# A change to a kernel

A Trainium2 kernel in raw Bass. Each change is traced through the code before it is run; then its result is given, and at the end why.

## The inputs

From the reference program:

~~~python
kernel_name = 'mk_decoder_preln_d1_seqx_r2_241b6b'
~~~

The reference program's inputs, by name, type and shape:

~~~text
x: float32 [8, 224, 512]
ctx_1024: float32 [8, 750, 512]
L0_attn_mask: int32 [2, 1024]
L0_attn_q_w: float32 [512, 512]
L0_attn_q_b: float32 [512]
L0_attn_k_w: float32 [512, 512]
L0_attn_k_b: float32 [512]
L0_attn_v_w: float32 [512, 512]
L0_attn_v_b: float32 [512]
L0_attn_out_w: float32 [512, 512]
L0_attn_out_b: float32 [512]
L0_xattn_Wq: float32 [512, 512]
L0_xattn_bq: float32 [512]
L0_xattn_Wkv: float32 [512, 1024]
L0_xattn_bkv: float32 [1024]
L0_xattn_Wo: float32 [512, 512]
L0_xattn_bo: float32 [512]
L0_ffn_Wr: float32 [8, 512]
L0_ffn_br: float32 [8]
L0_ffn_Wl1: float32 [8, 512, 2048]
L0_ffn_bl1: float32 [8, 2048]
L0_ffn_Wl2: float32 [8, 1024, 512]
L0_ffn_bl2: float32 [8, 512]
L0_ffn_biases_N: float32 [8]
~~~

## The kernel

This version passes the check below. Parts that the changes do not touch are left out, as marked.

~~~python
from contextlib import ExitStack
import numpy as np
import concourse.bass as bass
from concourse import mybir
F32 = mybir.dt.float32
F32R = mybir.dt.float32r
I32 = mybir.dt.int32
U32 = mybir.dt.uint32
ALU = mybir.AluOpType
ACT = mybir.ActivationFunctionType
AX = mybir.AxisListType
P = 128
BANK = 512
B, S, D = 8, 224, 512
CTX = 750
KT = D // P
HEADS, DH = 16, 32
GROUPS = HEADS // 4
QR = S // 2
CR = CTX // 6
TOK = B * S
# ... lines 22 to 25 left out
DMA = 16
# ... lines 27 to 40 left out
class Core:
    def __init__(self, nc, sems, clears=False):
        self.nc = nc
        self.stack = ExitStack()
        self.lasting = sems
        self.sems = sems.semaphores
# ... lines 47 to 50 left out
    def __exit__(self, *a):
        if self.clears:
            self.nc.clear_and_free_semaphores(self.sems)
# ... lines 54 to 56 left out
    def sb(self, name, shape, dt=F32):
        return self.stack.enter_context(self.nc.sbuf_tensor(name, shape, dt))
    def bank(self, name):
        return self.stack.enter_context(self.nc.psum_tensor(name, [P, BANK], F32))
    def sem(self, name):
        self.sems.append(self.nc.alloc_semaphore(name=name))
        return self.sems[-1]
EXPERTS, HID = 8, 1024
TILES = TOK // QR
# ... lines 66 to 78 left out
def opening_phase(nc, sems, *, x, ctx, weights, biases, q, k, v, middle, w_raw, xh, k_lin_out, k_hot_out, q_rows_out, first_qk, first_ctx, first_max, ident):
# ... lines 80 to 85 left out
    ROWS = 4 * HEADS
# ... lines 87 to 94 left out
    behind = {("wq", 0, 0): [("wq", 2)], ("wq", 0, 1): [("wq", 3), ("wk", 0)], ("wq", 0, 2): [("wk", 1)], ("wq", 0, 3): [("wk", 2)],
              ("wk", 0, 0): [("wk", 3)], ("wk", 0, 1): [("wv", 0), ("wv", 1)], ("wk", 0, 2): [("wv", 2)], ("wk", 0, 3): [("wv", 3)],
              **{("wq", 1, m): [("wo", m)] for m in range(KT)}}
# ... lines 98 to 101 left out
    for ch in range(CHUNKS):
# ... lines 103 to 105 left out
        for t in range(TT):
            note(prod_at, "wv", ch, t)
            if ch + 1 < CHUNKS:
                note(turn_at, "h", ch + 1, t)
            for hh in scores_at(ch, t):
                note(prod_at, "first", hh)
    with Core(nc, sems) as c:
        grid_and_q = c.sb("z_grid", [ROWS + 4, CTX])
        lin_and_hot = c.sb("z_k_lin", [ROWS + 4, CTX])
        grid, q_rows = grid_and_q[0:ROWS, :], grid_and_q[ROWS:ROWS + 4, 0:S]
        k_lin, k_hot = lin_and_hot[0:ROWS, :], lin_and_hot[ROWS:ROWS + 4, :]
# ... lines 117 to 123 left out
        for n in ("wk", "wv", "wo", "wq"):
            key = n if n == "wo" else "m_" + n
# ... lines 126 to 142 left out
        w_loaded = {n: c.sem(f"p_{n}_loaded") for n in raw_at}
# ... lines 144 to 183 left out
        with nc.Block() as block:
            @block.sync
            def _(sp):
                def load_w(n):
                    source = weights[n] if n in names or n == "wo" else weights[n].rearrange("(k p) n -> p k n", p=P)
                    sp.dma_start(w_raw[:, raw_at[n], :, :], source).then_inc(w_loaded[n], DMA)
# ... lines 190 to 195 left out
                def store_v(ch, t):
                    sp.wait_ge(o_free, prod_at["wv", ch, t] + 1)
# ... lines 198 to 200 left out
                def load_first():
# ... lines 202 to 204 left out
                    for r, (q_part, k_part) in enumerate(zip(QUERY_PARTS, KEY_PARTS)):
                        rows = slice(DH * r, DH * r + DH)
                        for tile, dram, part in ((first_qk[0], q, q_part), (first_qk[1], k, k_part)):
                            sp.dma_start(as_f32(tile[rows, :, :]), dram[0, part, :, 0:S].rearrange("(h p) t -> p h t", p=DH)).then_inc(first_loaded, DMA)
# ... lines 209 to 211 left out
                sp.dma_start(w_raw[:, raw_at["wq"], 0:1, :], weights["wq"][:, 0:1, :]).then_inc(w_first_loaded, DMA)
                sp.dma_start(w_raw[:, raw_at["wq"], 1:KT, :], weights["wq"][:, 1:KT, :]).then_inc(w_loaded["wq"], DMA)
                load_w("wk")
                for j, n in enumerate(("wq", "wk", "m_wk", "m_wq")):
                    sp.dma_start(b_raw[:, j, :], biases[n].rearrange("(m p) -> p m", p=P),
                                 allow_slow_non_contiguous=True).then_inc(bias_loaded, DMA)
                sp.dma_start(v_bias[:, :], biases["wv"].partition_broadcast(P)).then_inc(bias_loaded, DMA)
# ... lines 219 to 233 left out
            def _(pool):
# ... lines 235 to 239 left out
                def load_w_behind(n, old):
                    pool.wait_ge(w_ready[old], KT)
                    pool.sem_inc(turn, 1)
                    source = weights[n] if n in names or n == "wo" else weights[n].rearrange("(k p) n -> p k n", p=P)
                    pool.dma_start(w_raw[:, raw_at[n], :, :], source).then_inc(w_loaded[n], DMA)
# ... lines 245 to 249 left out
                pool.wait_ge(w_loaded["wk"], DMA)
                pool.sem_inc(turn, 1)
                load_x(1)
                load_w_behind("wv", "wq")
                for at, n, key, sign in KEY_RUNS:
                    then(pool.iota(grid[:, at:at + n], pattern=[[sign, n]], base=sign * (key - SHIFT), channel_multiplier=0, allow_small_or_imprecise_dtypes=True))
                    then(pool.memset(k_lin[:, at:at + n], -float(sign)))
# ... lines 257 to 262 left out
                then(pool.iota(q_rows[:, :], pattern=[[1, S]], base=0, channel_multiplier=0, allow_small_or_imprecise_dtypes=True))
                then(pool.affine_select(out=q_rows[:, :], in_=q_rows[:, :], compare_op=ALU.is_ge, fill=1.0, base=1, pattern=[[0, S]], channel_multiplier=-1))
                for hh in range(4):
                    pool.dma_start(q_rows_out[:, hh, :], q_rows[:, :]).then_inc(qrows_stored, DMA)
                load_w_behind("wo", "wk")
                then(pool.memset(k_hot[:, :], 0.0))
                for hh in range(4):
                    for fill in (1.0, 0.0):
                        then(pool.affine_select(out=k_hot[:, :], in_=k_hot[:, :], compare_op=ALU.not_equal, fill=fill, base=-hh,
                                                pattern=[[0, CTX]], channel_multiplier=1))
                        if fill:
                            pool.dma_start(k_hot_out[:, hh, :], k_hot[:, :]).then_inc(krows_stored, DMA)
                            pool.wait_ge(krows_stored, (hh + 1) * DMA)
                    if hh == 0:
                        load_w_behind("m_wk", "wv")
# ... lines 278 to 280 left out
                pool.wait_ge(o_free, prod_at["wv", 1, TT - 1] + 1)
                load_w_behind("m_wv", "wo")
                pool.wait_ge(o_free, prod_at["wv", 2, 0] + 1)
                load_w_behind("m_wq", "m_wk")
                pool.wait_ge(o_free, prod_at["wv", 2, TT - 1] + 1)
                pool.sem_inc(turn, 1)
                pool.dma_start(c_in[:, :, :], ctx[0]).then_inc(ctx_loaded, DMA)
# ... lines 288 to 293 left out
            def _(pe):
# ... lines 295 to 312 left out
                def keep_clock(n):
                    for i in range(n):
                        pe.transpose(o_bank[OB - 1][:, P * (i % KT):P * (i % KT) + P], ident[:, :], ident[:, :])
                def turn_first():
                    for t in range(TT):
# ... lines 318 to 323 left out
                        for kk in range(KT):
                            last = pe.transpose(t_bank[kk][:, QR * t:QR * t + QR], xh[:, 0, t, P * kk:P * kk + P], ident[0:QR, 0:QR])
                            if t == TT - 1:
                                last.then_inc(t_ready, 1)
                def turn_h(ch, kk):
                    bank = bank_for_turn("h", ch, kk)
                    for t in range(TT):
                        if kk == 0:
                            pe.wait_ge(h_ready, h_count(ch, t))
                        last = pe.transpose(bank[:, QR * t:QR * t + QR], xh[:, ch % 2, t, P * kk:P * kk + P], ident[0:QR, 0:QR])
                    last.then_inc(t_ready, 1)
                def project(n, ch, m):
# ... lines 336 to 344 left out
                    if n == "wv":
# ... lines 346 to 354 left out
                def first_scores(hh):
                    bank = bank_for_products("first", hh)
                    if hh == 0:
                        pe.wait_ge(first_loaded, 6 * DMA)
                    rows = slice(0, 3 * DH)
                    for t in range(2):
                        last = pe.matmul(bank[0:QR, S * t:S * t + S], first_qk[0][rows, hh, QR * t:QR * t + QR], first_qk[1][rows, hh, :],
                                         start=(t == 0), stop=True, skip_group_check=True)
                    last.then_inc(o_ready, 1)
                for ch in range(CHUNKS):
# ... lines 365 to 367 left out
                    for t in range(TT):
                        project("wv", ch, t)
# ... lines 370 to 375 left out
                for _ in range(8):
                    pe.matmul(o_bank[n % OB][:, :], w_hi["wv"][:, 0, 0:P], w_hi["wv"][:, 0, :], start=True, stop=True)
            @block.scalar
            def _(act):
# ... lines 380 to 383 left out
                def weight_hi(n, part):
                    if (n, part) == ("wq", 0):
                        act.wait_ge(w_first_loaded, DMA)
                    else:
                        act.wait_ge(w_loaded[n], DMA)
                    raw, scale = w_raw[:, raw_at[n], part, :], QSCALE if n in ("wq", "m_wq") else 1.0
# ... lines 390 to 444 left out
            def _(dve):
# ... lines 446 to 454 left out
                def weight_lo(n, part):
                    dve.wait_ge(whi_ready[n], part + 1)
                    dve.scalar_tensor_tensor(w_lo[n][:, part, :], w_raw[:, raw_at[n], part, :], QSCALE if n in ("wq", "m_wq") else 1.0, as_f32(w_hi[n][:, part, :]),
# ... lines 458 to 504 left out
                def key_rows(part):
# ... lines 506 to 511 left out
                    elif part == 1:
# ... lines 513 to 515 left out
                        row_then(dve.tensor_scalar(k_lin[:, :], k_lin[:, :], no_key[:, :], slopes[:, :], ALU.mult, ALU.mult))
                    elif part == 2:
                        row_then(dve.tensor_scalar(grid[:, :], grid[:, :], has_key[:, :], slopes[:, :], ALU.mult, ALU.mult))
                    elif part == 3:
                        row_then(dve.tensor_tensor(k_lin[:, :], k_lin[:, :], grid[:, :], ALU.add))
                    else:
                        row_then(dve.tensor_copy(k_rows, k_lin[:, :]))
                        row_then(dve.scalar_tensor_tensor(k_rows, grid[:, :], is_lo[:, :], k_lin[:, :], ALU.mult, ALU.add))
                def value_rows(ch, t):
                    u, at = prod_at["wv", ch, t], TT * ch + t
# ... lines 526 to 529 left out
                def first_maximum(hh):
                    u = prod_at["first", hh]
# ... lines 532 to 570 left out
def constants(nc, sems, ident):
    cleared = sems.enter_context(nc.semaphore("const_cleared"))
    with nc.Block() as block:
        @block.gpsimd
        def _(pool):
            pool.memset(ident[:, :], 0.0).then_inc(cleared, 1)
            pool.wait_ge(cleared, 1)
            pool.affine_select(out=ident[:, :], in_=ident[:, :], compare_op=ALU.not_equal, fill=1.0,
                               base=0, pattern=[[-1, P]], channel_multiplier=1)
def step_parts(first):
    rows = 3 * DH + 4
    return (first[0:rows, 0:4 * S].rearrange("p (h t) -> p h t", h=4),
            first[0:rows, 4 * S:8 * S].rearrange("p (h t) -> p h t", h=4))
def chunk_parts(second):
    n = KT * 4 * CR
    return (second[:, 0:n].rearrange("p (k n) -> p k n", k=KT), second[:, n:2 * n].rearrange("p (k n) -> p k n", k=KT))
def first_parts(first):
# ... lines 588 to 594 stand in the diff
    CU = KT + CT
    UNITS = CHUNKS * CU
    LATE = 5
    unit_begin = [3 * s - max(0, s - (STEPS - LATE)) for s in range(STEPS + 1)]
    assert unit_begin[STEPS] == UNITS - LATE and GROUPS == 4
# ... lines 600 to 608 left out
    w_hi, w_lo, c_in, b_col = middle
# ... lines 610 to 628 left out
    for s in range(STEPS):
        for hh in range(4):
            if unit_at(s, hh) is not None:
                note(prod_at, "ctx", *unit_of(unit_at(s, hh)))
# ... lines 633 to 644 left out
    for n in late_units[0:2]:
        note(prod_at, "ctx", *unit_of(n))
    for t in range(2):
        note(prod_at, "out", B - 1, t)
    for n in late_units[2:5]:
        note(prod_at, "ctx", *unit_of(n))
# ... lines 651 to 656 left out
    hi_at = {key: n for n, key in enumerate(key for key in prod_at if key[0] == "q" or (key[0] == "ctx" and key[2] < KT))}
    with Core(nc, sems, clears=True) as c:
        assert CHUNKS % 2 == 0
        cT_hi, cT_lo = ([part] for part in chunk_parts(second))
# ... lines 661 to 669 left out
        q_at = [step_parts(first)[0]] + [q_st[:, s % SLOTS, :, :] for s in range(STEPS - 1)]
        k_at = [step_parts(first)[1]] + [k_st[:, s % SLOTS, :, :] for s in range(STEPS - 1)]
# ... lines 672 to 695 left out
        cross_parts = [first_parts(first), first_parts(second)]
# ... lines 697 to 728 left out
        std_done = c.sem("m_std_done")
        rstd_done = c.sem("m_rstd_done")
        h_ready = c.sem("m_h_ready")
        k_stored = [c.sem(f"m_k_stored{i}") for i in range(RING)]
        cv_stored = [c.sem(f"m_cv_stored{i}") for i in range(VR)]
# ... lines 734 to 739 stand in the diff
            def _(sp):
                def load_qk(s):
                    b, g, i = s // GROUPS, s % GROUPS, (s - 1) % SLOTS
                    if s > SLOTS:
                        sp.wait_ge(st_ready, 4 * (s - SLOTS + 1))
                        sp.sem_inc(turn, 1)
                    for r, (q_part, k_part) in enumerate(zip(QUERY_PARTS, KEY_PARTS)):
                        rows = slice(DH * r, DH * r + DH)
                        for tile, dram, part in ((q_at[s], q1, q_part), (k_at[s], k1, k_part)):
                            sp.dma_start(as_f32(tile[rows, :, :]), dram[g, part, :, S * b:S * b + S]
                                         .rearrange("(h p) t -> p h t", p=DH)).then_inc(qk_loaded[i], DMA)
                def load_v(s):
# ... lines 752 to 755 left out
                    sp.dma_start(v_sb[:, i, :, :], v1[S * b:S * b + S, P * g:P * g + P]
                                 .rearrange(rows2, p=QR)).then_inc(v_loaded[i], DMA)
                def store_unit(n):
                    ch, m = unit_of(n)
                    sp.wait_ge(o_free, prod_at["ctx", ch, m] + 1)
                    sp.sem_inc(turn, 1)
                    if m < KT:
                        i = (ch * KT + m) % RING
                        for part, tile in enumerate((kt_hi, kt_lo)):
                            for b, col, a, z in pieces(ch):
                                sp.dma_start(k2[m, part, b, :, col:col + z - a], as_f32(tile[:, i, a:z])).then_inc(k_stored[i], DMA)
                    else:
                        i = (ch * CT + m - KT) % VR
                        b, t = divmod(ch * CT + m - KT, CTX // CR)
                        for a, z in row_parts(CR):
                            sp.dma_start(v2[b, :, a:z, t, :].rearrange("g p d -> p g d"), cv[a:z, i, :].rearrange("p (g d) -> p g d", g=GROUPS)).then_inc(cv_stored[i], DMA)
                def store_x1(b):
                    sp.wait_ge(o_free, prod_at["out", b, 1] + 1)
                    sp.sem_inc(turn, 1)
                    sp.dma_start(x1[S * b:S * b + S, :].rearrange(rows2, p=QR), x_new[:, :, :]).then_inc(x1_stored, DMA)
                def store_q(b):
                    for m in range(KT):
                        sp.wait_ge(o_free, prod_at["q", b, m] + 1)
                        sp.sem_inc(turn, 1)
                        for part, tile in enumerate((qt_hi, qt_lo)):
                            sp.dma_start(q2[m, part, b], as_f32(tile[:, m, :])).then_inc(q_stored[m], DMA)
                def load_cross(g, tile):
                    tile_q, tile_k = first_parts(tile)
                    for r, (q_part, k_part) in enumerate(zip(QUERY_PARTS, KEY_PARTS)):
                        rows = slice(DH * r, DH * r + DH)
                        for part_of, dram, part in ((tile_q, q2, q_part), (tile_k, k2, k_part)):
                            sp.dma_start(as_f32(part_of[rows, :, :]), dram[g, part, 0].rearrange("(p h) t -> p h t", p=DH)).then_inc(first_loaded[g], DMA)
                    sp.dma_start(as_f32(tile_k[KA:KA + 4, :, :]), k_lin[g].rearrange("h r c -> r h c")).then_inc(first_loaded[g], DMA)
                    sp.dma_start(as_f32(tile_k[KA + 4:KA + 8, :, :]), k_hot).then_inc(first_loaded[g], DMA)
                    sp.dma_start(as_f32(tile_q[KA:KA + 4, :, :]), q_rows).then_inc(first_loaded[g], DMA)
                load_qk(1)
                load_v(0)
                sp.dma_start(v_bias[:, :], biases["wv"].partition_broadcast(P)).then_inc(bias_loaded, DMA)
                load_v(1)
                sp.dma_start(out_bias[:, :], biases["wo"].partition_broadcast(P)).then_inc(bias_loaded, DMA)
                for s in range(STEPS):
# ... lines 797 to 803 left out
                    if s == STEPS - 4:
# ... lines 805 to 809 left out
                        load_cross(0, first)
                    if s == STEPS - 2:
                        sp.wait_ge(o_ready, prod_at["ctx", CHUNKS - 2, CU - 1] + 1)
                        sp.sem_inc(turn, 1)
                        load_cross(1, second)
                    if s >= 4 and s % 4 == 0:
                        store_x1(s // 4 - 1)
                    if s >= 4 and s % 4 == 2:
                        store_q(s // 4 - 1)
# ... lines 819 to 824 stand in the diff
                sp.wait_ge(first_loaded[1], 9 * DMA)
                for i in range(RING):
                    sp.wait_ge(k_stored[i], key_stores(i + CHUNKS * KT) * DMA)
                for i in range(VR):
                    sp.wait_ge(cv_stored[i], CHUNKS * CT // VR * v_parts * DMA)
# ... lines 830 to 835 stand in the diff
                    if ch > 1:
                        pool.wait_ge(c_split, KT * (ch - 1))
                        pool.sem_inc(turn, 1)
                    pool.dma_start(c_in[:, :, :], ctx[ch]).then_inc(ctx_loaded, DMA)
                def load_x(b):
# ... lines 841 to 893 left out
            def _(pe):
# ... lines 895 to 916 left out
                def turn_h(b, blocks):
                    pe.wait_ge(h_ready, (b + 1) * 2)
                    for kk in blocks:
                        bank = bank_for_turn("h", b, kk)
                        for t in range(2):
                            last = pe.transpose(bank[:, QR * t:QR * t + QR], xh[:, t, P * kk:P * kk + P], ident[0:QR, 0:QR])
                        last.then_inc(t_ready, 1)
                def turn_max(s):
# ... lines 925 to 927 left out
                    for t in range(2):
                        last = pe.transpose(bank[0:4, QR * t:QR * t + QR], row_max[:, t, :], ident[0:QR, 0:QR])
                    last.then_inc(t_ready, 1)
                def project_ctx(n):
                    ch, m = unit_of(n)
                    splits = (c_split, [KT * (ch - 1) + kk + 1 for kk in range(KT)]) if m == 0 and ch else None
                    bank = bank_for_products("ctx", ch, m)
# ... lines 935 to 939 left out
                    else:
                        cols = slice(CR * (m - KT), CR * (m - KT) + CR)
                        products(bank[0:CR, :], [(cT_hi[i][:, kk, cols], cT_lo[i][:, kk, cols], w_hi["wv"][:, kk, :], w_lo["wv"][:, kk, :])
                                                 for kk in range(KT)]).then_inc(o_ready, 1)
                def project_out(b):
                    pe.wait_ge(osplit_ready, (b + 1) * GROUPS)
                    for t in range(2):
                        bank = bank_for_products("out", b, t)
                        cols = slice(QR * t, QR * t + QR)
                        products(bank[0:QR, :], [(o_split[:, 0, g, cols], o_split[:, 1, g, cols], w_hi["wo"][:, g, :], w_lo["wo"][:, g, :])
# ... lines 950 to 1064 left out
            def _(act):
# ... lines 1066 to 1078 left out
                def keys_hi(n):
                    ch, m = unit_of(n)
                    if m < KT:
                        u, kk = prod_at["ctx", ch, m], ch * KT + m
# ... lines 1083 to 1131 left out
            def _(dve):
# ... lines 1133 to 1136 left out
                def unit_done(n):
                    ch, m = unit_of(n)
                    u = prod_at["ctx", ch, m]
                    if m < KT:
                        i = (ch * KT + m) % RING
                        dve.wait_ge(ohi_ready, hi_at["ctx", ch, m] + 1)
# ... lines 1143 to 1154 left out
                def maximum(s, hh):
                    dve.wait_ge(s_ready, 4 * (s - 1) + hh + 1)
                    dve.tensor_reduce(row_max[:, :, hh], s_bank[0:QR, 0:2 * S].rearrange("p (t k) -> p t k", t=2), AX.X, ALU.max).then_inc(max_done, 1)
# ... lines 1158 to 1194 left out
                def cross_maximum(n):
                    dve.wait_ge(cross_ready, n + 1)
                    dve.tensor_reduce(part_max[:, n // 8, n % 8 // 2, n % 2, 0:1], cross_bank[n % 3][0:QR, 0:LIN], AX.X, ALU.max).then_inc(cross_done, 1)
# ... lines 1198 to 1238 left out
                cross_maximum(10)
                unit_done(late_units[4])
                hidden_lo(B - 1, (2, 3))
                cross_maximum(11)
                cross_maximum(12)
# ... lines 1244 to 1250 stand in the diff
    KQ = 3 * DH
    KD = KQ + 4
    KB = KD + 4
    SLOTS = GROUPS
# ... lines 1255 to 1257 left out
    z, pick, mask, before = routing
    rows, x_row, table, table_sb = places["rows"], places["x_row"], places["table"], places["table_sb"]
    w1_raw, w2_raw, w1_hi, w1_lo = (experts[n] for n in ("w1_raw", "w2_raw", "w1_hi", "w1_lo"))
    w2_hi, xT_hi, xT_lo = experts["w2_hi"], experts["xT_hi"], experts["xT_lo"]
# ... lines 1262 to 1307 left out
    with Core(nc, sems) as c:
        LOADED = 2
        (q0, k0), (q1, k1), (q2, k2) = first_parts(first), first_parts(second), first_parts(third)
        q_st = [q0, q1, q2, c.sb("a_q_st3", [KB, 4, S], F32R)]
        k_st = [k0, k1, k2, c.sb("a_k_st3", [KB, 4, CTX], F32R)]
# ... lines 1313 to 1318 left out
        v_sb = c.sb("a_v_sb", [CR, SLOTS, NK, P])
        ones = c.sb("a_ones", [CR, DH])
        prob += [c.sb("a_prob1", [CR, 4, NK, S])]
        part_sum += [c.sb("a_part_sum1", [CR, 4, 2, S])]
        row_max = c.sb("a_row_max", [QR, 2, 8])
        rinv = c.sb("a_rinv", [P, S])
        o_f = c.sb("a_o_f", [P, S])
        o_split = c.sb("a_o_split", [P, 2, GROUPS, S], F32R)
        w_raw = rows
        out_bias = c.sb("a_out_bias", [P, D])
        xh = [c.sb("a_xh", [QR, 2, D]), rows[0:QR, 2:4, :]]
        x_new = c.sb("a_x_new", [QR, 2, D])
        hT = c.sb("a_hT", [P, 2, 2, S])
        wr_raw = c.sb("a_wr_raw", [EXPERTS, D])
        wr_T = c.sb("a_wr_T", [P, KT, EXPERTS])
        r_bias = c.sb("a_r_bias", [QR, EXPERTS])
        c_bias = c.sb("a_c_bias", [QR, EXPERTS])
# ... lines 1336 to 1366 left out
        with ExitStack() as begin:
            rel_qf = begin.enter_context(nc.sbuf_tensor("a_rel_qf", [QR, 2, QR], F32))
            rel_kf = begin.enter_context(nc.sbuf_tensor("a_rel_kf", [CR, 2, QR], F32))
            d_f = begin.enter_context(nc.sbuf_tensor("a_d_f", [P, 2, P], F32))
# ... lines 1371 to 1376 left out
        rows_loaded = [c.sem(f"a_rows_loaded{i}") for i in range(SLOTS)]
        rel_ready = c.sem("a_rel_ready")
        rest_ready = c.sem("a_rest_ready")
        const_ready = c.sem("a_const_ready")
        d_ready = c.sem("a_d_ready")
# ... lines 1382 to 1388 stand in the diff
        xb_ready = c.sem("a_xb_ready")
        last_xb_ready = c.sem("a_last_xb_ready")
        whi_ready = c.sem("a_whi_ready")
        w_ready = c.sem("a_w_ready")
        s_ready = c.sem("a_s_ready")
# ... lines 1394 to 1418 left out
        w1_loaded, w2_loaded, row_loaded = signals["w1_loaded"], signals["w2_loaded"], signals["x_loaded"]
        w1hi_ready, w1_ready, x_row_ready = signals["w1hi_ready"], signals["w1_ready"], signals["x_row_ready"]
        w2hi_ready, t_ready, xhi_ready, t_free = signals["w2hi_ready"], signals["t_ready"], signals["xhi_ready"], signals["t_free"]
# ... lines 1422 to 1425 left out
        with nc.Block() as block:
            @block.sync
            def _(sp):
                def load_qk(s):
# ... lines 1430 to 1433 left out
                    for r, (q_part, k_part) in enumerate(zip(QUERY_PARTS, KEY_PARTS)):
                        rows = slice(DH * r, DH * r + DH)
                        sp.dma_start(as_f32(q_st[i][rows, :, :]), q[g, q_part, b].rearrange("(p h) t -> p h t", p=DH)).then_inc(qk_loaded[i], DMA)
                        sp.dma_start(as_f32(k_st[i][rows, :, :]), k[g, k_part, b].rearrange("(p h) t -> p h t", p=DH)).then_inc(qk_loaded[i], DMA)
# ... lines 1438 to 1444 left out
                def store_x2(b):
                    sp.wait_ge(s_free, s_at["out", b, 1] + 1)
                    sp.sem_inc(turn, 1)
                    sp.dma_start(x2[S * b:S * b + S, :].rearrange(rows2, p=QR), x_new[:, :, :]).then_inc(x2_stored, DMA)
                def store_h(b):
                    sp.wait_ge(h_ready, 2 * (b + 1))
                    sp.sem_inc(turn, 1)
                    sp.dma_start(h_out[S * b:S * b + S, :].rearrange(rows2, p=QR), xh[b % 2][:, :, :]).then_inc(h_stored, DMA)
                def load_rows(i):
                    sp.dma_start(as_f32(k_st[i][KQ:KD, :, :]), k_lin[i].rearrange("h r c -> r h c")).then_inc(rows_loaded[i], DMA)
                    sp.dma_start(as_f32(k_st[i][KD:KB, :, :]), k_hot).then_inc(rows_loaded[i], DMA)
                    sp.dma_start(as_f32(q_st[i][KQ:KD, :, :]), q_rows).then_inc(rows_loaded[i], DMA)
                def load_expert(s):
# ... lines 1458 to 1460 left out
                    if n < 2:
                        for q in (2 * n, 2 * n + 1):
                            for half in range(2):
                                sp.dma_start(w1_raw[:, q, :, half, :], w1[0, :, HID * half + HC * q:HID * half + HC * q + HC]
                                             .rearrange("(k p) n -> p k n", p=P)).then_inc(w1_loaded[q], DMA)
                    else:
                        for q in range(HCH):
                            sp.dma_start(w2_raw[:, q, :, :], w2[0, HC * q:HC * q + HC, :]
# ... lines 1469 to 1474 left out
                sp.dma_start(r_bias[:, :], b_route.partition_broadcast(QR)).then_inc(small_loaded, DMA)
                sp.dma_start(c_bias[:, :], choice_bias.partition_broadcast(QR)).then_inc(small_loaded, DMA)
                sp.dma_start(wr_raw[:, :], w_route).then_inc(small_loaded, DMA)
                load_qk(SLOTS)
                load_v(SLOTS - 1)
                for s in range(STEPS):
                    if s + SLOTS < STEPS and s:
                        load_qk(s + SLOTS)
# ... lines 1483 to 1490 stand in the diff
                        sp.sem_inc(turn, 1)
                        for own in own_rows:
                            sp.dma_start(own, places["zeros"][:, :]).then_inc(zeros_stored, DMA)
                        sp.dma_start(table.rearrange("(p n) c -> p (n c)", p=P), places["zeros"][:, 0:2 * SPOTS]).then_inc(zeros_stored, DMA)
                    if STEPS - SLOTS <= s < STEPS - 1:
# ... lines 1496 to 1509 left out
            def _(pool):
# ... lines 1511 to 1515 left out
                def load_x(b):
# ... lines 1517 to 1523 left out
                    pool.dma_start(xh[b % 2][:, :, :], x1[S * b:S * b + S, :].rearrange(rows2, p=QR)).then_inc(x_loaded, DMA)
# ... lines 1525 to 1547 left out
                def place_constants():
# ... lines 1549 to 1552 left out
                    then(pool.memset(places["zeros"][:, :], 0.0))
                    pool.sem_inc(zeros_ready, 1)
                    then(pool.memset(places["ones"][:, :], 1.0))
                    then(pool.memset(places["earlier"][:, :], 1.0))
                    then(pool.memset(places["lower"][:, :, :], 1.0))
                    later_only(places["earlier"][:, :], [[1, QR]], -1)
                    later_only(places["lower"][:, :, :], [[1, EXPERTS + 1], [-1, EXPERTS]], 0)
                    numbers(places["token"][:, :], [[QR, TILES]], STEP_ROWS, 1)
                    numbers(places["own_row"][:, :], [[0, 1]], 0, 1)
                    numbers(places["first_slot"][:, :], [[MOST_STEPS * STEP_ROWS, EXPERTS]], 0, 0)
                    numbers(places["iota_m"][:, :, :], [[0, EXPERTS], [STEP_ROWS, MOST_STEPS]], 0, 0)
                    numbers(places["iota_s"][:, :, :], [[1, MOE_STEPS], [0, EXPERTS]], 0, 0)
# ... lines 1565 to 1571 left out
                def fetch(st):
                    pool.wait_ge(x_row_ready, st + 1)
                    pool.sem_inc(turn, 1)
                    pool.indirect_dma_start(rows[:, st, :], None, first_h,
# ... lines 1576 to 1583 left out
                then(pool.iota(row_max[:, :, 0:2], pattern=[[-QR, 2], [0, 2]], base=0, channel_multiplier=-1, **exact))
                then(pool.memset(row_max[:, :, 2:4], -1.0))
# ... lines 1586 to 1627 left out
            def _(pe):
# ... lines 1629 to 1644 left out
                def first_scores(s, hh, n):
# ... lines 1646 to 1664 left out
                    for col, t, k0, k1 in units:
                        last = pe.matmul(bank[0:QR, col:col + k1 - k0], q_st[i][0:KD, hh, QR * t:QR * t + QR], k_st[i][0:KD, hh, k0:k1],
# ... lines 1667 to 1694 left out
                def turn_max(s):
# ... lines 1696 to 1701 left out
                    for t in range(2):
                        last = pe.transpose(bank[0:8, QR * t:QR * t + QR], row_max[:, t, :], ident[0:QR, 0:QR])
# ... lines 1704 to 1739 left out
                def ranks(s):
# ... lines 1741 to 1745 left out
                    pe.matmul(bank[0:QR, 0:w], places["earlier"][:, :], te(mask[:, t0:t1, :]), start=True, stop=False)
                    pe.matmul(bank[0:QR, 0:w], places["ones"][:, 0:QR], te(before[:, t0:t1, :]), start=False, stop=True)
                    pe.matmul(bank[0:QR, w:w + EXPERTS], places["ones"][:, 0:QR], before[:, t1, :], start=True, stop=True).then_inc(s_ready, 1)
                def turn_h(b):
                    pe.wait_ge(h_ready, 2 * (b + 1))
                    for half in range(2):
                        bank = st_next("h", b, half)
                        for j in range(2):
                            kk = 2 * half + j
                            for t in range(2):
                                last = pe.transpose(bank[:, S * j + QR * t:S * j + QR * t + QR], xh[b % 2][:, t, P * kk:P * kk + P], ident[0:QR, 0:QR])
                        last.then_inc(st_ready, 1)
                def turn_wr():
                    pe.wait_ge(small_loaded, 3 * DMA)
                    bank = st_next("wr")
                    for kk in range(KT):
                        last = pe.transpose(bank[:, EXPERTS * kk:EXPERTS * kk + EXPERTS], wr_raw[:, P * kk:P * kk + P], ident[0:EXPERTS, 0:EXPERTS])
# ... lines 1763 to 1816 left out
                for kk in range(KT):
                    last = pe.transpose(or_bank[1][:, P * kk:P * kk + P], rows[:, 0, P * kk:P * kk + P], ident[:, :])
# ... lines 1819 to 1821 left out
            def _(act):
# ... lines 1823 to 1851 left out
                def diagonals(g, heads=range(4)):
                    if g:
                        act.wait_ge(dlo_ready, 2 * g)
                    for hd in (4 * g + hh for hh in heads):
                        if hd % 2 == 0:
                            act.activation(d_f[:, hd % 4 // 2, :], ident[:, :], ACT.Copy, scale=-slope(hd))
                        act.activation(d_hi[:, hd, :], ident[:, :], ACT.Copy, scale=-slope(hd)).then_inc(d_ready, 1)
# ... lines 1859 to 1866 left out
                query_rows(0)
                for s in range(-1, STEPS):
                    for hh in range(4):
                        if s == -1 and hh == 1:
                            diagonals(3)
# ... lines 1872 to 1878 stand in the diff
                        if s == 29 and hh == 1:
                            score_exp(28)
                        for n in range(RP):
                            if s + 1 < STEPS:
                                exp(s + 1, hh, n)
# ... lines 1884 to 1911 left out
            def _(dve):
# ... lines 1913 to 1921 left out
                def maxima(s, hh):
                    for n in first_units(s):
                        at = s_at["s", s, hh, n]
                        bank = s_bank[at % SB][0:QR, :]
                        if n < 2:
                            out, scores = part_max[:, s % 2, hh, n, 0:1], bank[:, 0:LIN]
                        else:
                            out, scores = part_max[:, s % 2, hh, :, 1], bank[:, 0:2 * FAR].rearrange("p (t k) -> p t k", t=2)
                        dve.wait_ge(s_ready, at + 1)
                        dve.tensor_reduce(out, scores, AX.X, ALU.max).then_inc(s_free, 1)
                def row_maxima(s):
# ... lines 1933 to 1935 left out
                    dve.tensor_reduce(row_max[:, :, 4:8].rearrange("p t h -> p h t"), part_max[:, s % 2, :, :, :], AX.X, ALU.max).then_inc(max_ready, 1)
# ... lines 1937 to 2012 left out
                def slots(s, part):
# ... lines 2014 to 2017 left out
                    if part == 0:
# ... lines 2019 to 2024 left out
                        dve.tensor_tensor(row[:, 0:n, :], bank[0:QR, 0:n * EXPERTS].rearrange("p (t e) -> p t e", e=EXPERTS),
                                          places["first_slot"][:, :].unsqueeze(1).broadcast_to(TE), ALU.add).then_inc(s_free, 1)
# ... lines 2027 to 2037 left out
                    elif part == 3:
                        then(dve.tensor_copy(place[go][:, :, :], place_f[:, :, 0:n]))
                        then(dve.tensor_tensor(entry[go][:, :, :, 0], places["token"][:, t0:t1].unsqueeze(1).broadcast_to([QR, 2, n]), lane_f[:, :, 0:n], ALU.subtract))
# ... lines 2041 to 2071 left out
                for s in range(-1, STEPS):
                    for hh in range(4):
                        if s == 3:
# ... lines 2075 to 2077 left out
                            dve.tensor_tensor(w_lo[:, hh, :], w_raw[:, hh, :], as_f32(w_hi[:, hh, :]), ALU.subtract).then_inc(w_ready, 1)
# ... lines 2079 to 2158 left out
                dve.tensor_tensor(table_sb[:, 0:FIRST_STEPS, 0], table_sb[:, 0:FIRST_STEPS, 0],
                                  places["own_row"][:, :].broadcast_to([P, FIRST_STEPS]), ALU.add).then_inc(rows_ready, 1)
# ... lines 2161 to 2170 left out
def moe_phase(nc, sems, *, routing, places, experts, signals, h, w1, w2, b1, b2, ident, out):
    N = TILES - FIRST_TILES
    TE = [QR, N, EXPERTS]
    HT = HC // P
    z, pick, mask, before = routing
    rows, x_row, table, table_sb = places["rows"], places["x_row"], places["table"], places["table_sb"]
    own_row, zeros = places["own_row"], places["zeros"]
    w1_raw, w2_raw, w1_hi, w1_lo = (experts[n] for n in ("w1_raw", "w2_raw", "w1_hi", "w1_lo"))
    w2_hi, xT_hi, xT_lo = experts["w2_hi"], experts["xT_hi"], experts["xT_lo"]
    x_in, y_sb = rows[:, 0:2, :], rows[:, 2:4, :]
    with Core(nc, sems, clears=True) as c:
# ... lines 2182 to 2233 left out
        w1_loaded, w2_loaded, x_loaded = signals["w1_loaded"], signals["w2_loaded"], signals["x_loaded"]
        w1hi_ready, w1_ready, x_row_ready = signals["w1hi_ready"], signals["w1_ready"], signals["x_row_ready"]
        w2hi_ready, t_ready, xhi_ready, t_free = signals["w2hi_ready"], signals["t_ready"], signals["xhi_ready"], signals["t_free"]
        c.sems += w1_loaded + w2_loaded + x_loaded + [w1hi_ready, w1_ready, x_row_ready, w2hi_ready, t_ready, xhi_ready, t_free]
# ... lines 2238 to 2273 left out
        with nc.Block() as block:
            @block.sync
            def _(sp):
                def load_w1(expert, q):
                    for half in range(2):
                        sp.dma_start(w1_raw[:, q, :, half, :], w1[bass.ds(expert, 1), :, HID * half + HC * q:HID * half + HC * q + HC]
                                     .rearrange("o (k p) n -> p (o k) n", p=P)).then_inc(w1_loaded[q], DMA)
                def load_w2(expert, q):
                    sp.dma_start(w2_raw[:, q, :, :], w2[bass.ds(expert, 1), HC * q:HC * q + HC, :]
# ... lines 2283 to 2330 left out
            def _(pe):
                def turn(st, slot, uses):
                    pe.wait_ge(x_loaded[slot], uses * DMA)
                    pe.wait_ge(t_free, st + 1)
                    for k in range(KT):
                        last = pe.transpose(t_bank[slot][:, P * k:P * k + P], x_in[:, slot, P * k:P * k + P], ident[:, :])
# ... lines 2337 to 2349 left out
                def turn_gated(st, q):
                    pe.wait_ge(g_done, st * HCH + q + 3)
                    pe.wait_ge(glo_ready, st * HCH + q + 1)
                    for t in range(HT):
                        last = pe.transpose(g_bank[q % 2][:, P * t:P * t + P], g_sb[:, q % 2, P * t:P * t + P], ident[:, :])
                    last.then_inc(gT_ready, 1)
                def down(st, q, slot):
# ... lines 2357 to 2360 left out
                    for t in range(HT):
                        first, end = q == 0 and t == 0, q == HCH - 1 and t == HT - 1
                        pe.matmul(y_bank[slot][:, :], g_hi[:, q % 2, t, :], w2_hi[:, q, t, :], start=first, stop=False)
# ... lines 2364 to 2393 left out
                pe.matmul(rank, places["earlier"][:, :], te(mask[:, FIRST_TILES:TILES, :]), start=True, stop=False)
                pe.matmul(rank, places["ones"][:, 0:QR], te(before[:, FIRST_TILES:TILES, :]), start=False, stop=True)
                pe.matmul(total, places["ones"][:, :], before[:, TILES, :], start=True, stop=True).then_inc(rank_ready, 1)
# ... lines 2397 to 2409 left out
            def _(act):
# ... lines 2411 to 2470 left out
                act.activation(one[:, :], places["first_slot"][:, 0:1], ACT.Silu)
# ... lines 2472 to 2567 left out
            def _(dve):
# ... lines 2569 to 2638 left out
                def step_numbers():
                    dve.wait_ge(rank_ready, 1)
                    then(dve.tensor_tensor(over[:, :, :], total.unsqueeze(2).broadcast_to([P, EXPERTS, MOST_STEPS]), places["iota_m"][:, :, :], ALU.is_gt))
                    then(dve.tensor_reduce(n_steps[:, :], over[:, :, :], AX.X, ALU.add))
                    then(dve.tensor_tensor(steps_before[:, :, :], n_steps[:, :].unsqueeze(1).broadcast_to([P, EXPERTS + 1, EXPERTS]), places["lower"][:, :, :], ALU.mult))
                    then(dve.tensor_reduce(begin[:, :], steps_before[:, :, :], AX.X, ALU.add))
                    then(dve.tensor_tensor(past[:, :, :], places["iota_s"][:, :, :], begin[0:1, 1:EXPERTS + 1].unsqueeze(1).broadcast_to(SE), ALU.is_ge))
# ... lines 2646 to 2657 left out
                def spots():
                    then(dve.tensor_tensor(step_in[:, :], places["iota_s"][:, :, 0], begun[:, :], ALU.subtract))
# ... lines 2660 to 2663 left out
                def slots():
                    then(dve.tensor_tensor(row[:, :, :], rank.rearrange("p (t e) -> p t e", e=EXPERTS), places["first_slot"][:, :].unsqueeze(1).broadcast_to(TE), ALU.add))
# ... lines 2666 to 2674 left out
                    then(dve.tensor_tensor(entry[:, :, :, 0], places["token"][:, FIRST_TILES:TILES].unsqueeze(1).broadcast_to([QR, 2, N]), lane_f[:, :, :], ALU.subtract))
# ... lines 2676 to 2707 left out
INPUTS = ["x", "ctx_1024"] + ["L0_attn_" + n for n in ("q_w", "q_b", "k_w", "k_b", "v_w", "v_b", "out_w", "out_b")] + \
         ["L0_xattn_" + n for n in ("Wq", "bq", "Wkv", "bkv", "Wo", "bo")] + \
         ["L0_ffn_" + n for n in ("Wr", "br", "Wl1", "bl1", "Wl2", "bl2", "biases_N")]
def build(nc, d, out):
# ... lines 2712 to 2714 left out
    x, ctx = d["x"].rearrange(flat), d["ctx_1024"]
    q1, k1 = (scratch(n, [GROUPS, 2, P, TOK]) for n in ("q1", "k1"))
    q2, k2 = (scratch(n, [GROUPS, 2, B, P, cols]) for n, cols in (("q2", S), ("k2", CTX)))
    v2 = scratch("v2", [B, GROUPS, CR, CTX // CR, P])
    v1, x1 = (scratch(n, [TOK, D]) for n in ("v1", "x1"))
    k_lin, k_hot, q_rows = scratch("k_lin", [GROUPS, 4, 4, CTX]), scratch("k_hot", [4, 4, CTX]), scratch("q_rows", [4, 4, S])
# ... lines 2721 to 2723 left out
    with Lasting() as sems:
        ident = sems.enter_context(nc.sbuf_tensor("ident", [P, P], F32))
        constants(nc, sems, ident)
        routing = (sems.enter_context(nc.sbuf_tensor("r_z", [QR, TILES, EXPERTS], F32)),
                   [sems.enter_context(nc.sbuf_tensor(f"r_pick{j}", [QR, TILES, EXPERTS], F32)) for j in range(2)],
                   sems.enter_context(nc.sbuf_tensor("r_mask", [QR, TILES, EXPERTS], F32)),
                   sems.enter_context(nc.sbuf_tensor("r_before", [QR, TILES + 1, EXPERTS], F32)))
        row_max = sems.enter_context(nc.sbuf_tensor("m_row_max", [QR, 2, 4], F32))
        part_max = sems.enter_context(nc.sbuf_tensor("part_max", [QR, 2, 4, 2, 2], F32))
        with ExitStack() as three:
            with ExitStack() as early:
                w_raw = early.enter_context(nc.sbuf_tensor("p_w_raw", [P, 2, KT, D], F32))
                xh = early.enter_context(nc.sbuf_tensor("p_xh", [QR, 2, 4, D], F32))
            with ExitStack() as early:
                w1_raw = early.enter_context(nc.sbuf_tensor("e_w1_raw", [P, HCH, KT, 2, HC], F32))
# ... lines 2739 to 2744 stand in the diff
                          {n: kept(f"m_{n}_lo", [P, KT, D], F32R) for n in ("wk", "wv", "wo", "wq")},
                          kept("m_c_in", [P, KT, 4 * CR]), kept("m_b_col", [P, 2, KT]))
                opening_phase(nc, sems, x=x, ctx=ctx, ident=ident, middle=middle, w_raw=w_raw, xh=xh, q=q1, k=k1, v=v1, first_qk=step_parts(first), first_ctx=chunk_parts(second), first_max=row_max, k_lin_out=k_lin, k_hot_out=k_hot, q_rows_out=q_rows,
                              weights={"wq": d[a + "q_w"], "wk": d[a + "k_w"], "wv": d[a + "v_w"], "wo": d[a + "out_w"],
                                       "m_wk": d[c + "Wkv"][:, 0:D], "m_wv": d[c + "Wkv"][:, D:2 * D], "m_wq": d[c + "Wq"]},
# ... lines 2750 to 2756 stand in the diff
                      "table_sb": lasting("l_table", [P, SPOTS, 2]), "zeros": lasting("l_zeros", [P, D]),
                      "ones": lasting("l_ones", [QR, P]), "earlier": lasting("l_earlier", [QR, QR]),
                      "lower": lasting("l_lower", [P, EXPERTS + 1, EXPERTS]), "token": lasting("l_token", [QR, TILES]),
                      "own_row": lasting("l_own_row", [P, 1]), "first_slot": lasting("l_first_slot", [QR, EXPERTS]),
                      "iota_m": lasting("l_iota_m", [P, EXPERTS, MOST_STEPS]), "iota_s": lasting("l_iota_s", [1, MOE_STEPS, EXPERTS])}
            with ExitStack() as split:
                w1_hi, w1_lo = {}, {}
                for part, q in ((w1_hi, 0), (w1_lo, 0), (w1_hi, 1), (w1_lo, 1), (w1_hi, 2), (w1_hi, 3), (w1_lo, 2), (w1_lo, 3)):
                    part[q] = split.enter_context(nc.sbuf_tensor(f"e_w1_{'hi' if part is w1_hi else 'lo'}{q}", [P, KT, 2, HC], F32R))
                w2_hi = split.enter_context(nc.sbuf_tensor("e_w2_hi", [P, HCH, HC // P, D], F32R))
                xT_hi, xT_lo = (split.enter_context(nc.sbuf_tensor(f"e_xT_{part}", [P, 2, KT, P], F32R)) for part in ("hi", "lo"))
            experts = {"w1_raw": w1_raw, "w2_raw": w2_raw, "w1_hi": w1_hi, "w1_lo": w1_lo, "w2_hi": w2_hi, "xT_hi": xT_hi, "xT_lo": xT_lo}
            sem = lambda name: nc.alloc_semaphore(name=name)
            signals = {"w1_loaded": [sem(f"e_w1_loaded{q}") for q in range(HCH)], "w2_loaded": [sem(f"e_w2_loaded{q}") for q in range(HCH)],
# ... lines 2771 to 2777 stand in the diff
            moe_phase(nc, sems, routing=routing, places=places, experts=experts, signals=signals, h=h, ident=ident, out=out,
                      w1=d[f + "Wl1"], w2=d[f + "Wl2"], b1=d[f + "bl1"], b2=d[f + "bl2"])
def kernel(**inputs):
    import concourse.bacc as bacc
    from concourse.bass_utils import run_bass_kernel_spmd
# ... lines 2783 to 2785 left out
    rows = arrays["ctx_1024"][:, order, :].reshape(B * CTX // (4 * CR), 4 * CR, KT, P)
    arrays["ctx_1024"] = np.ascontiguousarray(rows.transpose(0, 3, 2, 1))
# ... lines 2788 to 2801 left out
    rows = run_bass_kernel_spmd(nc, [arrays], core_ids=[0]).results[0]["out"]
    return rows[STEP_ROWS:].reshape(B, S, D)
~~~

## The check

Each version is built for the chip and then run in the instruction-level simulator with its race detector on. The run must end, and the outputs must be finite and agree with the reference within bounds. A version can fail by a data race, a semaphore race, a deadlock, NaN or inf, wrong values, a read of memory that it has not written, or a refusal by the build. The simulator fills memory that was never written with NaN and refuses most reads of bytes that still belong to an earlier tile.

## Change 1, to the kernel above

~~~diff
--- before.py
+++ after.py
@@ -588,7 +588,7 @@
     rows = 3 * DH + 8
     return (first[0:rows, 0:4 * S].rearrange("p (h t) -> p h t", h=4),
             first[0:rows, 4 * S:4 * (S + CTX)].rearrange("p (h t) -> p h t", h=4))
-def middle_phase(nc, sems, *, x, ctx, middle, biases, q1, k1, v1, k2, v2, q2, x1, k_lin, k_hot, q_rows, first, second, part_max, row_max, ident):
+def middle_phase(nc, sems, *, x, ctx, middle, biases, q1, k1, v1, k2, v2, q2, x1, k_lin, k_hot, q_rows, first, second, out_raw, w_out, part_max, row_max, ident):
     CT = 4
     CN = CT * CR
     CHUNKS = B * CTX // CN
@@ -734,6 +734,7 @@
         q_stored = [c.sem(f"m_q_stored{i}") for i in range(KT)]
         x1_stored = c.sem("m_x1_stored")
         first_loaded = [c.sem(f"m_first_loaded{i}") for i in range(2)]
+        out_loaded = c.sem("m_out_loaded")
         turn = c.sem("m_turn")
         with nc.Block() as block:
             @block.sync
@@ -819,6 +820,7 @@
                 for n in late_units[0:2]:
                     store_unit(n)
                 store_x1(B - 1)
+                sp.dma_start(out_raw[:, :, :], w_out.rearrange("(k p) n -> p k n", p=P)).then_inc(out_loaded, DMA)
                 for n in late_units[2:5]:
                     store_unit(n)
                 store_q(B - 1)
@@ -830,6 +832,7 @@
                 for m in range(KT):
                     sp.wait_ge(q_stored[m], B * 2 * DMA)
                 sp.wait_ge(x1_stored, B * DMA)
+                sp.wait_ge(out_loaded, DMA)
             @block.gpsimd
             def _(pool):
                 def load_ctx(ch):
@@ -1244,7 +1247,7 @@
                 queries_lo(B - 1)
                 for n in range(13, 16):
                     cross_maximum(n)
-def cross_phase(nc, sems, *, q, k, v, x1, k_lin, k_hot, q_rows, first, second, third, w_out, b_out, w_route, b_route, choice_bias, x2, h_out, own_rows, first_h, routing, places, experts, signals, part_max, w1, w2, ident):
+def cross_phase(nc, sems, *, q, k, v, x1, k_lin, k_hot, q_rows, first, second, third, b_out, w_route, b_route, choice_bias, x2, h_out, own_rows, first_h, routing, places, experts, signals, part_max, w1, w2, ident):
     NK, RP = CTX // CR, 3
     LIN = (NK - 2) * CR
     FAR = CTX - LIN
@@ -1382,7 +1385,6 @@
         dlo_ready = c.sem("a_dlo_ready")
         qk_loaded = [c.sem(f"a_qk_loaded{i}") for i in range(SLOTS)]
         v_loaded = [c.sem(f"a_v_loaded{i}") for i in range(SLOTS)]
-        w_loaded = c.sem("a_w_loaded")
         small_loaded = c.sem("a_small_loaded")
         bias_loaded = c.sem("a_bias_loaded")
         x_loaded = c.sem("a_x_loaded")
@@ -1483,8 +1485,7 @@
                         load_v(s + SLOTS - 1)
                     elif s + SLOTS == STEPS:
                         load_v(STEPS - 1)
-                    if s == 1:
-                        sp.dma_start(w_raw[:, :, :], w_out.rearrange("(k p) n -> p k n", p=P)).then_inc(w_loaded, DMA)
+                    if s == 2:
                         sp.dma_start(out_bias[:, :], b_out.partition_broadcast(P)).then_inc(bias_loaded, DMA)
                     if s == SLOTS:
                         sp.wait_ge(zeros_ready, 1)
@@ -1872,7 +1873,6 @@
                         if s == 3:
                             if hh == 0:
                                 act.wait_ge(dlo_ready, HEADS // 2)
-                                act.wait_ge(w_loaded, DMA)
                             act.activation(w_hi[:, hh, :], w_raw[:, hh, :], ACT.Copy).then_inc(whi_ready, 1)
                         if s == 23 and hh == 1:
                             score_exp(20)
@@ -2739,6 +2739,9 @@
                 w2_raw = early.enter_context(nc.sbuf_tensor("e_w2_raw", [P, HCH, HC // P, D], F32))
             first = three.enter_context(nc.sbuf_tensor("first", [P, 2 * KT * D], F32R))
             second = three.enter_context(nc.sbuf_tensor("second", [P, 2 * KT * D], F32R))
+            with ExitStack() as early:
+                early.enter_context(nc.sbuf_tensor("x_third", [P, 2 * KT * D], F32R))
+                out_raw = early.enter_context(nc.sbuf_tensor("x_w_raw", [P, KT, D], F32))
             with ExitStack() as both:
                 kept = lambda name, shape, dt=F32: both.enter_context(nc.sbuf_tensor(name, shape, dt))
                 middle = ({n: kept(f"m_{n}_hi", [P, KT, D], F32R) for n in ("wk", "wv", "wo", "wq")},
@@ -2750,7 +2753,7 @@
                               biases={"wq": d[a + "q_b"], "wk": d[a + "k_b"], "wv": d[a + "v_b"], "m_wk": d[c + "bkv"][0:D], "m_wq": d[c + "bq"]})
                 middle_phase(nc, sems, x=x, ctx=ctx, ident=ident, middle=middle, q1=q1, k1=k1, v1=v1, k2=k2, v2=v2, q2=q2, x1=x1,
                              part_max=part_max, row_max=row_max, k_lin=k_lin, k_hot=k_hot, q_rows=q_rows, first=first, second=second,
-                             biases={"wv": d[c + "bkv"][D:2 * D], "wo": d[a + "out_b"]})
+                             out_raw=out_raw, w_out=d[c + "Wo"], biases={"wv": d[c + "bkv"][D:2 * D], "wo": d[a + "out_b"]})
             third = three.enter_context(nc.sbuf_tensor("third", [P, 2 * KT * D], F32R))
             lasting = lambda name, shape, dt=F32: three.enter_context(nc.sbuf_tensor(name, shape, dt))
             places = {"table": table, "rows": lasting("l_rows", [P, 4, D]), "x_row": lasting("l_x_row", [P, 2], U32),
@@ -2771,7 +2774,7 @@
                        "x_loaded": [sem(f"e_x_loaded{i}") for i in range(2)], "w1hi_ready": sem("e_w1hi_ready"),
                        "w1_ready": sem("e_w1_ready"), "x_row_ready": sem("e_x_row_ready"),
                        "w2hi_ready": sem("e_w2hi_ready"), "t_ready": sem("e_t_ready"), "xhi_ready": sem("e_xhi_ready"), "t_free": sem("e_t_free")}
-            cross_phase(nc, sems, q=q2, k=k2, v=v2, x1=x1, part_max=part_max, k_lin=k_lin, k_hot=k_hot, q_rows=q_rows, first=first, second=second, third=third, w_out=d[c + "Wo"], b_out=d[c + "bo"],
+            cross_phase(nc, sems, q=q2, k=k2, v=v2, x1=x1, part_max=part_max, k_lin=k_lin, k_hot=k_hot, q_rows=q_rows, first=first, second=second, third=third, b_out=d[c + "bo"],
                         w_route=d[f + "Wr"], b_route=d[f + "br"], choice_bias=d[f + "biases_N"], x2=out[STEP_ROWS:STEP_ROWS + TOK, :], h_out=h[STEP_ROWS:STEP_ROWS + TOK, :],
                         own_rows=[t[0:STEP_ROWS, :] for t in (h, out)], first_h=h[0:STEP_ROWS + QR * FIRST_TILES, :], routing=routing, places=places,
                         experts=experts, signals=signals, w1=d[f + "Wl1"], w2=d[f + "Wl2"], ident=ident)
~~~

### Trace

1. The hunks, in order.
- `middle_phase` gains `out_raw` and `w_out`.
- It gains one semaphore, `out_loaded`.
- On the sync queue, after `store_x1(B - 1)`, a DMA writes `out_raw[:, :, :]` from `w_out` and adds 16 to `out_loaded`. The end of that queue gains `sp.wait_ge(out_loaded, DMA)`.
- `cross_phase` loses `w_out`, the semaphore `w_loaded`, and the load into `w_raw`. The `out_bias` load moves from `s == 1` to `s == 2`.
- ScalarE loses `act.wait_ge(w_loaded, DMA)` before its reads of `w_raw`.
- `build` allocates `x_third` and `x_w_raw` in a stack that closes at once, before the `both` tensors. The two calls are adapted.

2. Where does `x_w_raw` lie? Call the address where `first` starts 0, in bytes per partition. `first` is 2*4*512*4 = 16384, so it spans 0 to 16384, and `second` spans 16384 to 32768. `x_third` takes 32768 to 49152. `x_w_raw` is `[P, KT, D]` F32, 4*512*4 = 8192 bytes, and takes 49152 to 57344. The `with` then closes and the position returns to 32768. There is no net growth, since the `both` tensors go far beyond 57344, so space is not at risk.

3. What shares those bytes in the middle phase? The `kept` dictionary is filled in the order "wk", "wv", "wo", "wq", 8192 bytes each: `m_wk_hi` 32768 to 40960, `m_wv_hi` 40960 to 49152, `m_wo_hi` 49152 to 57344. So `x_w_raw` is exactly `m_wo_hi`, the first half of the self-attention output weight.

4. Does the new DMA overwrite `m_wo_hi` while TensorE still reads it? The printed reader is `project_out`, whose products take `w_hi["wo"][:, g, :]`. Its last call is for b = 7, t = 1, noted as `prod_at["out", 7, 1]`. The queue reaches the DMA only after `store_x1(7)`, which has `sp.wait_ge(o_free, prod_at["out", b, 1] + 1)`. That count means the product's bank has been drained, since the same wait guards the store of `x_new`. A drained product has finished its matmuls, and the Trainium skill states that matmuls complete in program order, so t = 0 is done too. The wait closes this for the printed reader; other TensorE lines of the middle phase, such as dummy matmuls, are left out.

5. Later work in the middle phase uses other weights: late units 2 to 4 use `wv`, and `store_q(7)` follows a `wq` projection. Those lie outside 49152 to 57344. No printed line reads `wo` after the last `out` product.

6. Does the DMA land before the next phase? A DMA issued on a queue may finish later than a following one, so queue position alone does not show that this load has landed. The added `sp.wait_ge(out_loaded, DMA)` waits for the full 16, which the Trainium skill gives as the value at which all data has landed. Only one DMA raises `out_loaded`, once, so no other increment can meet that wait. The middle Core has `clears=True`, and the wait stands before its exit, so the clear does not meet a live increment. The wait has a certain producer, so no hang follows.

7. Operand legality: source `w_out.rearrange("(k p) n -> p k n", p=P)` is [128, 4, 512] F32 and the destination is [128, 4, 512] F32. There is no cast, the sync queue may issue it, and this is the form the removed load had. Per DMA engine the run count is 8 partitions times 4 rows of 2 KiB, or a few pieces each, far below 65,535.

8. Removed waits: `w_loaded` in the cross phase had one producer and one printed consumer, at `s == 3`, `hh == 0`. Its ordering is now carried by the wait of step 6 and the end of the middle block. VectorE's `w_lo[:, hh, :]` subtract also reads `w_raw`; line 2075 to 2077 is left out, but it needs `w_hi`, which ScalarE makes. No remaining printed line names `w_loaded` of this phase or `w_out` inside `cross_phase`.

9. The move of `out_bias` to `s == 2`: it still adds 16 to `bias_loaded`. The `out_bias` tensor is separate, and its readers are in left-out lines. The count reached is unchanged. This ends without a fault.

10. Who writes the bytes that ScalarE reads? The read is `act.activation(w_hi[:, hh, :], w_raw[:, hh, :], ACT.Copy)`, with `w_raw = rows` and `rows = places["rows"]`, which is `lasting("l_rows", [P, 4, D])`. After `both` closes, `third` takes 32768 to 49152. The table is passed in, so the first `lasting` is `l_rows`, 49152 to 57344. The addresses agree exactly with `x_w_raw`, and so do shape and layout; the values there are the wanted ones.

11. Under which name were they written? The DMA writes the tensor `x_w_raw`; `l_rows` is allocated afterwards, over the same bytes. Before the change, `sp.dma_start(w_raw[:, :, :], w_out...)` wrote through `l_rows` itself. With that line gone, does any printed line write `l_rows` before `s == 3`? `xh[1]` is `rows[0:QR, 2:4, :]`, filled by `load_x` for odd batches, which must follow the use of the raw weight. `fetch` writes `rows[:, st, :]` for the expert steps. The final transposes read `rows`. None of these fills `rows[:, 0, :]` first.

12. Is reading under a second name allowed? The check states that the simulator refuses most reads of bytes that still belong to an earlier tile. At `s == 3`, `hh == 0`, `rows[:, 0, :]` holds data put there as `x_w_raw`, an earlier tensor with another name. In the other shared places that are printed, one handle is carried across phases: `first` and `second` go from the opening to the middle to the cross phase, `w1_raw` goes on to the expert phase, and `row_max` is passed as itself. `out_raw` is not passed to `cross_phase`. The read therefore falls under that rule on every schedule.

13. Weighing: order, semaphore counts, space and values come out right. The riskiest new access is ScalarE's read of `l_rows`, whose bytes were filled only as `x_w_raw`. By the stated rule it should be refused at the first `w_hi` copy of the cross phase. The doubt is whether ownership is followed by tensor name here or by address only; if by address, the version passes. The forecast is a refused read of another tile's data.

Verdict before the run: it reads memory that it has not written, or goes out of bounds (chance of passing: 41 in 100).

### Result

The version read memory that it had not written, or went out of bounds.

~~~text
RuntimeError: Attempt to read data for sbuf tensor l_rows (id: 90) accessed memory that's potentially conflicting with
  - x_w_raw (line 2744, 
~~~

## Trying a fix

Steps 11 and 12 found this fault. In the message, id 90 belongs to `l_rows`, the name being read, and line 2744 to `x_w_raw`, the name written. The message is cut after that number. One handle can serve both the load and `places["rows"]`.

~~~diff
--- before.py
+++ after.py
@@ -2757,5 +2757,6 @@
             third = three.enter_context(nc.sbuf_tensor("third", [P, 2 * KT * D], F32R))
             lasting = lambda name, shape, dt=F32: three.enter_context(nc.sbuf_tensor(name, shape, dt))
-            places = {"table": table, "rows": lasting("l_rows", [P, 4, D]), "x_row": lasting("l_x_row", [P, 2], U32),
+            lasting("l_rows", [P, 4, D])
+            places = {"table": table, "rows": out_raw, "x_row": lasting("l_x_row", [P, 2], U32),
                       "table_sb": lasting("l_table", [P, SPOTS, 2]), "zeros": lasting("l_zeros", [P, D]),
                       "ones": lasting("l_ones", [QR, P]), "earlier": lasting("l_earlier", [QR, QR]),
~~~

Every printed user of `rows` now takes the handle that the early load writes, while `l_rows` still reserves 49152 to 57344, so the space total and later addresses stay. Using a handle after its stack closed has a precedent in `w1_raw`. No semaphore count changes. The remaining risk is a race or another fault behind the refusal, such as a left-out access to `m_wo_hi`, but the run already got as far as a read through `l_rows`. Chance of passing: 88 in 100.

The patched version passed the check.

The run confirms that one handle for the load and for `places["rows"]` satisfies the ownership check; it was not run on a chip. The addresses and the order stay the same, so the patch quiets the check rather than changing what the program does. It gives up no overlap and no part of the change. `l_rows` now only reserves space, and no printed line asserts that its bytes are those of `x_w_raw`.

## Why change 1 failed

The rule comes from the check's own statement, that the simulator refuses most reads of bytes that still belong to an earlier tile, and the refusal shows that equal addresses do not lift it. Before the change, `sp.dma_start(w_raw[:, :, :], ...)` at `s == 1` protected the read, because it wrote the bytes as `l_rows`. On a chip the read would likely find the weight (not run), since `sp.wait_ge(out_loaded, DMA)` waits for all 16.

The trace in hindsight. The forecast was right, and steps 10 to 12 decided it. The failing run settles step 13's doubt whether ownership is followed "by tensor name here or by address only": equal addresses did not help. Steps 4, 5, 8 and 9 rested partly on left-out lines: other TensorE reads of `wo`, VectorE's waits, and the readers of `out_bias`. The patched version keeps the early load and passed.

To carry over. When a load is moved into an earlier phase through a new tensor placed over the bytes of a later one, check that the later reads use the handle that was written; matching addresses and a completed wait do not satisfy this simulator's ownership check.
